# A change to a kernel

A Trainium2 kernel in raw Bass. Each change is traced through the code before it is run; then its result is given, and at the end why.

## The inputs

The reference program's inputs, by name, type and shape:

~~~text
x: float32 [3125, 64]
src: int32 [53125]
dst: int32 [53125]
edge_attr_16: float32 [53125, 16]
L0_gnn_W1: float32 [64, 64]
L0_gnn_b1: float32 [64]
L0_gnn_W2: float32 [64, 64]
L0_gnn_b2: float32 [64]
L0_gnn_gamma: float32 [64]
L0_gnn_beta: float32 [64]
L1_gnn_W1: float32 [64, 256]
L1_gnn_b1: float32 [256]
L1_gnn_W2: float32 [256, 256]
L1_gnn_b2: float32 [256]
L1_gnn_W3: float32 [256, 64]
L1_gnn_b3: float32 [64]
L2_gnn_enc_W: float32 [64, 64]
L2_gnn_enc_b: float32 [64]
L2_gnn_msg_W1: float32 [3, 144, 64]
L2_gnn_msg_b1: float32 [3, 64]
L2_gnn_msg_W2: float32 [3, 64, 64]
L2_gnn_msg_b2: float32 [3, 64]
L2_gnn_gru_Wih: float32 [3, 64, 192]
L2_gnn_gru_Whh: float32 [3, 64, 192]
L2_gnn_gru_bih: float32 [3, 192]
L2_gnn_gru_bhh: float32 [3, 192]
L2_gnn_ro_W1: float32 [64, 64]
L2_gnn_ro_b1: float32 [64]
L2_gnn_ro_W2: float32 [64, 64]
L2_gnn_ro_b2: float32 [64]
L3_gnn_W1: float32 [64, 64]
L3_gnn_a_src1: float32 [64]
L3_gnn_a_dst1: float32 [64]
L3_gnn_b1: float32 [64]
L3_gnn_W2: float32 [64, 64]
L3_gnn_a_src2: float32 [64]
L3_gnn_a_dst2: float32 [64]
L3_gnn_b2: float32 [64]
~~~

## The kernel

This version passes the check below. Parts that the changes do not touch are left out, as marked.

~~~python
from contextlib import ExitStack
import concourse.bass as bass
from concourse import mybir
F32 = mybir.dt.float32
I32 = mybir.dt.int32
I16 = mybir.dt.int16
BF16 = mybir.dt.bfloat16
F8 = mybir.dt.float8e4
ALU = mybir.AluOpType
ACT = mybir.ActivationFunctionType
AX = mybir.AxisListType
P = 128
N, E, D = 3125, 53125, 64
NT = -(-N // P)
NP = NT * P
COLS, GROUPS = 8, 4
SPAN = COLS * GROUPS
L = -(-E // P)
L = -(-L // SPAN) * SPAN
EP = P * L
NG = L // COLS
TRIPS = L // SPAN
RING, QRING, ERING = 8, 4, 4
W = D + 1
WG = D + 2
WX = D + 3
HID = 256
EF = 16
CH = 512
NC = -(-NP // CH)
# ... lines 31 to 33 left out
NLAYER = 3
# ... lines 35 to 71 left out
def arranged(phase):
# ... lines 73 to 76 left out
    table = {"gin": "sqrt", "gat": "exp"}.get(phase[:3])
    left = [(part, name, c) for c in range(NC) for name in names for part in "FW" if part == "W" or is_filled(name)]
    while left:
# ... lines 80 to 95 left out
        size = min(NT, (c + 1) * CH // P) - c * CH // P
        length = (cost(PRODUCT_COST, name, 0.95) if part == "F" else cost(COST, name, 0.65)) * (0.15 + 0.85 * size * P / CH)
        if needs != table:
            length, table = length + 1.3, needs
# ... lines 100 to 117 left out
class Hot:
    def __init__(self, hot):
        self.hot, self.u = hot, sum(hot)
        self.banks, self.skip = -(-self.u // 2), UMAX - self.u
        self.first = next(j for j in range(GROUPS) if hot[j])
    def cold(self, j):
        return COLS - self.hot[j]
    def places(self):
        out, n = [], 0
        for h in sorted(set(self.hot) - {0}):
            js = [j for j in range(GROUPS) if self.hot[j] == h]
# ... lines 129 to 131 left out
    def columns(self):
        return [j * COLS + COLS - h + x for h, js, _ in self.places() for j in js for x in range(h)]
# ... lines 134 to 139 stand in the diff
        n = len(TILES[q])
        if self.k < 2:
            return TILES[q][n - self.k * KEPT:]
        return TILES[q][int(self.k < 5):n - self.mixes(q)]
    def mixes(self, q):
        return 2 <= self.k < 5 and q == len(TILES) - 1
# ... lines 146 to 149 left out
TILES = [range(0, 7), range(7, 13), range(13, 19), range(19, NT)]
UMAX = 12
HOT, LAST = Hot((3, 3, 3, 3)), Hot((0, 0, 3, 3))
MIXED = 64 + 3 * EF
KEPT = 3
KEEPING = 2
SOURCED = 5
STEP, TOP, PEAK = 4194304.0, 1024.0, 32.0
PASSES = ([Pass(0, HOT, LAST), Pass(1, HOT, LAST)] + [Pass(2 + l, HOT, LAST) for l in range(NLAYER)]
# ... lines 159 to 168 left out
EBANK = 6
COMBOS = [(0, 0), (0, 1), (0, 2), (1, 0), (1, 1), (1, 2), (2, 0), (2, 1)]
# ... lines 171 to 183 left out
class Chain:
    def __init__(self, eng, sem):
        self.eng, self.sem, self.n = eng, sem, 0
    def link(self, ins):
        ins.then_inc(self.sem, 1)
        self.n += 1
        self.eng.wait_ge(self.sem, self.n)
    def mark(self, ins):
        ins.then_inc(self.sem, 1)
        self.n += 1
        return self.n
def build(nc, a, out):
    with ExitStack() as ctx:
        ctx.enter_context(nc.allow_non_contiguous_dma(reason="a few columns of one value per partition"))
        def sb(name, shape, dt=F32):
            return ctx.enter_context(nc.sbuf_tensor(name, shape, dt))
# ... lines 200 to 214 left out
        big = sb("big", [P, 8 * NP])
        PLACE = {0: 0, 2: 1, 3: 2, 4: 3, 5: 4, 7: 5, 6: 6, 1: 7}
        FM = [big[:, PLACE[k] * NP:(PLACE[k] + 1) * NP] for k in range(8)]
        spans = sb("spans", [P, NP])
        src_i = sb("src_i", [P, L], I32)
        dst_f = sb("dst_f", [P, L + 1])
# ... lines 221 to 224 left out
        xN = sb("xN", [P, NT, D])
        nodes = sb("nodes", [P, NT * (W + WG)])
        yN = nodes[:, 0:NT * W].rearrange("p (t d) -> p t d", t=NT)
        gN = nodes[:, NT * W:].rearrange("p (t d) -> p t d", t=NT)
# ... lines 229 to 234 left out
        mixed = nodes[:, 0:UMAX * P // 2].bitcast(BF16)
        beyond = NT * 3 * D // 2
        src_hot = [sb("src_hot", [P, UMAX * P], I16)[:], FM[7][:, beyond:beyond + UMAX * P // 2].bitcast(I16)]
# ... lines 238 to 244 stand in the diff
        ones = sb("ones", [P, 1])
        node_i = sb("node_i", [P, NT], I32)
# ... lines 247 to 249 left out
        first = sb("first", [P, NT])
# ... lines 251 to 265 left out
        below = sb("below", [P, 2])
# ... lines 267 to 297 left out
        w_e_parts = sb("w_e_parts", [P, 3, NLAYER * D], BF16)
# ... lines 299 to 309 left out
        gwx = sb("gwx", [D, 2, WX])
# ... lines 311 to 317 stand in the diff
            size = UMAX * P
            if way.k:
                return [mixed if way.mixes(len(TILES) - 1) and t == NT - 1 else eighths(t * size, size) for t in range(NT)]
            small = [t for q in range(len(TILES)) for t in way.by_scalar(q)]
            large = [t for q in range(len(TILES)) for t in way.by_vector(q)]
            return [eighths(small.index(t) * size, size) if t in small else
                    eighths((len(small) + 2 * large.index(t)) * size, 2 * size).bitcast(BF16) for t in range(NT)]
        def needed(way, tile):
            return tile[:, way.most.skip * P:]
        def made_tiles(way, q):
            size, n = UMAX * P, len(way.by_scalar(q))
            first = KEPT * q if way.k == 0 else way.by_scalar(q).start
            return eighths(first * size, n * size).bitcast(I16)
        def fed_tiles(way, q):
            size = UMAX * P
# ... lines 333 to 342 stand in the diff
        dst_i = gN.rearrange("p t d -> p (t d)")[:, 2 * L:3 * L - 14].bitcast(I32)
        dst_tail = ad_e[:].rearrange("p l o -> p (l o)")[:, 0:14].bitcast(I32)
        ps = ctx.enter_context(nc.psum_tensor("ps", [P, 8, 512], F32))
# ... lines 346 to 349 left out
        rows_ready, rows_in, rows_used = sem("rows_ready"), sem("rows_in"), sem("rows_used")
# ... lines 351 to 356 left out
        split_ready, numbered = sem("split_ready"), sem("numbered")
        src_hot_in = [sem(f"src_hot_in{s}") for s in range(2)]
        hot_ready, hot_used = sem("hot_ready"), sem("hot_used")
        hot_kept, hot_fed = ([sem(f"{name}{q}") for q in range(len(TILES))] for name in ("hot_kept", "hot_fed"))
# ... lines 361 to 374 left out
        sums_in = [sem(f"sums_in{c}") for c in range(NC)]
# ... lines 376 to 390 left out
        src_d, dst_d, x_d, ef_d = a["src"], a["dst"], a["x"], a["edge_attr_16"]
# ... lines 392 to 397 stand in the diff
        def chunk_of(table, c):
            return table.rearrange("(t p) d -> p t d", p=P)[:, tiles(c).start:tiles(c).stop]
        def chunk(x, c, width=D):
            return x[:, tiles(c).start:tiles(c).stop, 0:width]
        def rows_of(k, g):
            return ringG[:, slot_of(k, g), 0:COLS * PASSES[k].width]
# ... lines 404 to 459 left out
        def _(sp):
# ... lines 461 to 485 left out
            def load_hot_edges(l, i):
# ... lines 487 to 491 left out
                for h, js, n in unit.places():
                    for x in range(3):
                        rows, from_row = slice(64 + x * EF, 64 + (x + 1) * EF), COMBOS.index((x, 0)) * EF
# ... lines 495 to 527 left out
            def feed_piece(k, i, q):
                way, m = PASSES[k], k * TRIPS + i
                if i == 0:
                    sp.wait_ge(bank_done, BANKS_BEFORE[k])
                elif q < len(TILES) - 1:
                    sp.wait_ge(hot_used, (len(TILES) - 1) * (m - 1) + q + 1)
                else:
                    sp.wait_ge(bank_done, BANKS_BEFORE[k] + i * way.banks)
                sp.dma_start(fed_tiles(way, q), kept[q][i * P:(i + 1) * P, (way.fed(q).start - TILES[q].start) * UMAX * P // 2:
                                                                 (way.fed(q).stop - TILES[q].start) * UMAX * P // 2]
                             ).then_inc(hot_fed[q], 16)
            def feed_unit(k, i):
                for q in range(len(TILES)):
                    feed_piece(k, i, q)
# ... lines 542 to 560 left out
            sp.dma_start(first_d[0:NP].rearrange("(t p) o -> p (t o)", p=P), first[:]).then_inc(first_out, 16)
            sp.dma_start(first_d[NP:NP + 1], tail[P - 1:P, 1:2]).then_inc(first_out, 16)
            def load_first():
                sp.wait_ge(first_out, 32)
                sp.dma_start(nxt[:], first_d[1:NP + 1].rearrange("(t p) o -> p (t o)", p=P)).then_inc(first_in, 16)
                row = first_d.rearrange("n o -> (n o)")
                sp.dma_start(FM[1], row[0:NP].partition_broadcast(P)).then_inc(first_in, 16)
                sp.dma_start(FM[6], row[1:NP + 1].partition_broadcast(P)).then_inc(first_in, 16)
# ... lines 569 to 572 left out
            for k, (_, y) in enumerate(COMBOS):
                sp.dma_start(w_e_mix[k * EF:(k + 1) * EF], w_e_parts[k * EF:(k + 1) * EF, y]).then_inc(w_e_in, 16)
            next_sources(1)
            for c in range(NC):
# ... lines 577 to 583 stand in the diff
            for i in range(TRIPS):
                trip(1, i)
# ... lines 586 to 590 left out
            for l in range(NLAYER):
                next_sources(2 + l)
                for g in range(ERING):
                    load_edges(l, g)
                for c in range(NC):
# ... lines 596 to 608 stand in the diff
                load_hot_edges(l, 1)
# ... lines 610 to 620 stand in the diff
                for i in range(TRIPS):
                    trip(5 + l, i)
            for c in range(0, NC, 2):
                store(sp, c)
            sp.wait_ge(out_done, 16 * NC)
        @block.gpsimd
        def _(pool):
            def made(ins, n):
                ins.then_inc(consts_made, 1)
# ... lines 630 to 636 left out
            def gather_group(k, g):
                way, s, j = PASSES[k], slot_of(k, g), g % GROUPS
                table = x_d if k == 0 else tab[k][:, :]
# ... lines 640 to 646 left out
            def gather_pass(k):
                if k:
                    pool.wait_ge(table_out, 16 * NC * k)
                for g in range(NG):
                    gather_group(k, g)
            def gather_sums(k):
                for s in range(RING):
                    pool.wait_ge(slot_open[s], 16 * ((k + 1) * NG // RING + (s < (k + 1) * NG % RING)))
                source, width = (sums, D) if k < 5 else (sums_w, WG)
                for c in range(NC):
                    for t in tiles(c):
                        gather(gN[:, t, 0:width], source[:, :], end_i[:, t:t + 1]).then_inc(sums_in[c], 16)
# ... lines 659 to 673 left out
            for l in range(NLAYER):
# ... lines 675 to 678 left out
                pool.wait_ge(qtable_out, 16 * NC * (l + 1))
# ... lines 680 to 682 left out
            for l in range(2):
# ... lines 684 to 689 left out
                pool.wait_ge(adtab_out, 16 * NC * (l + 1))
# ... lines 691 to 694 left out
        def _(act):
            def evict(k, i, banks=None):
                way, m, unit = PASSES[k], k * TRIPS + i, PASSES[k].unit(i)
                banks = range(unit.banks) if banks is None else banks
                if m and banks.start == 0:
                    act.wait_ge(parts_used, m)
                if i == 0 and 2 <= k < 5 and banks.start == 0:
# ... lines 702 to 712 stand in the diff
                size, first = UMAX * P // 2, way.by_scalar(q).start - TILES[q].start
                act.wait_ge(lent_ready, len(TILES) * (k * TRIPS + i) + q + 1)
                act.dma_start(kept[q][i * P:(i + 1) * P, first * size:(first + len(way.by_scalar(q))) * size],
                              made_tiles(way, q)).then_inc(hot_kept[q], 16)
            def make_lent(k, i, q):
                way, m = PASSES[k], k * TRIPS + i
                if k < KEEPING and (i or q):
# ... lines 720 to 722 left out
                if k < KEEPING and i:
                    act.wait_ge(hot_kept[q], 16 * (k * TRIPS + i))
                if i == 0:
                    if q == 0 and k == 0:
                        act.wait_ge(numbered, 1)
                    elif q == 0:
                        act.wait_ge(bank_done, BANKS_BEFORE[k])
                        if k >= 2:
                            act.wait_ge(*done(f"pq{k - 2}", NC - 1))
# ... lines 732 to 735 left out
                for t in way.by_scalar(q):
                    ins = nc.scalar.activation(needed(way, hot_of(way)[t]), needed(way, src_hot[m % 2]),
                                               ACT.Abs_reciprocal_sqrt, bias=node_minus[:, t:t + 1], scale=STEP, saturate=False)
                ins.then_inc(lent_ready, 1)
            def zero_starts(g):
                act.dma_start(q_g[:, g * ZERO_W:(g + 1) * ZERO_W], zeros[:, 0:ZERO_W]).then_inc(zeros_out, 16)
            def clip(l, g):
                act.wait_ge(edge_summed, l * NG + g + 1)
                nc.scalar.activation(rows_of(2 + l, g), rows_of(2 + l, g), ACT.Relu).then_inc(clipped, 1)
            def weigh(l, g):
# ... lines 746 to 748 left out
                rows = rows_of(5 + l, g).rearrange("p (u d) -> p u d", d=WG)
                at = g * COLS + 1
                nc.scalar.copy(rows[:, :, 0], running_max[:, at:at + COLS]).then_inc(weighted, 1)
# ... lines 752 to 784 left out
            def drain(out_ap, in_ap, fn, bias=0.0):
                return nc.scalar.activation(out_ap, in_ap, fn, bias=bias)
            def run_wave(phase, work):
                for name, c in wave(phase):
                    if WHO[name] == "A":
                        if is_filled(name):
                            act.wait_ge(*FILL(name, c))
                        work[name](c, cols(c)).then_inc(done_a, 1)
            def bank(c, lo=0, hi=D):
                n = cols(c)
                return ps[lo:hi, c, 0:n.stop - n.start]
            def turn_to(array, rows=D):
                return lambda c, n: drain(array[0:rows, n], bank(c, 0, rows), ACT.Copy)
            def deviation(out_ap, squares):
                return nc.scalar.activation(out_ap, squares, ACT.Sqrt, bias=eps[:], scale=1.0 / D)
            def std(prev):
                def go(c, n):
                    act.wait_ge(*done(prev, c))
                    t = tiles(c)
                    return deviation(rstd[:, t.start:t.stop], stat[:, t.start:t.stop])
                return go
# ... lines 806 to 812 left out
            def attention_table(c, n):
# ... lines 814 to 825 left out
            act.dma_start(sums_w[EP:EP + 1, :], zeros[0:1, 0:WG]).then_inc(zeros_out, 16)
            act_pass(0)
            act.wait_ge(weights_in, 16 * len(weight_loads))
            for q in range(len(TILES)):
                act.wait_ge(hot_kept[q], 16 * TRIPS)
# ... lines 831 to 837 left out
            for l in range(2):
                nc.scalar.copy(gwx[:, l, 0:1], ps[0:D, 6, 4 * l:4 * l + 1])
                ins = nc.scalar.copy(gwx[:, l, W:WX], ps[0:D, 6, 4 * l + 1:4 * l + 3])
            ins.then_inc(prep_drained, 1)
            nc.scalar.activation(bn[:, 3:4], eps[0:D], ACT.Sqrt)
            run_wave("gin0", {
                "l0_T": turn_to(FM[0]),
                "l0_w1": lambda c, n: drain(FM[1][0:D, n], bank(c), ACT.Relu, c0[:, 0:1]),
                "l0_w2": lambda c, n: drain(FM[2][0:D, n], bank(c), ACT.Identity, c0[:, 1:2])})
# ... lines 847 to 854 left out
            for q in range(len(TILES)):
                act.wait_ge(hot_kept[q], 16 * TRIPS * KEEPING)
            run_wave("gin1", {
                "l1_T": turn_to(FM[0]),
                "l1_w1a": lambda c, n: drain(FM[1][:, n], bank(c, 0, P), ACT.Relu, c1[:, 0:1]),
                "l1_w1b": lambda c, n: drain(FM[2][:, n], bank(c, 0, P), ACT.Relu, c1[:, 1:2]),
                "l1_w2a": lambda c, n: drain(FM[3][:, n], bank(c, 0, P), ACT.Relu, c1[:, 2:3]),
                "l1_w2b": lambda c, n: drain(FM[4][:, n], bank(c, 0, P), ACT.Relu, c1[:, 3:4]),
                "l1_std": std("l1_back"), "l2_T": turn_to(FM[1])})
            for l in range(NLAYER):
                act_pass(2 + l)
                if l == 0:
                    run_wave("enc", {"enc": lambda c, n: drain(STATE[:, n], bank(c, D, P), ACT.Identity, enc_b[D:P])})
                def gates(c, n, l=l):
                    drain(FM[4][D:P, n], bank(c), ACT.Sigmoid, b_z[0:D, l, 0:1])
                    return drain(FM[3][D:P, n], bank(c, D, P), ACT.Sigmoid, b_r[D:P, l, 0:1])
                def new_value(c, n, l=l):
                    act.wait_ge(*done(f"cell{l}", c))
                    return drain(FM[5][D:P, n], FM[5][D:P, n], ACT.Tanh, b_n[D:P, l, 0:1])
                run_wave(f"gru{l}", {
# ... lines 875 to 881 stand in the diff
                nc.scalar.activation(tail_max[:, 1:2], tail_max[:, 1:2], ACT.Exp).then_inc(tail_scale, 1)
                def node_weights(c, n, l=l):
                    act.wait_ge(*done(f"gtop{l}", c))
                    t = tiles(c)
                    drain(gap3[:, t.start:t.stop], gap3[:, t.start:t.stop], ACT.Exp).then_inc(node_weighted, 1)
                    act.wait_ge(node_weighted, l * NC + c + 1)
                    for x in t:
                        nc.scalar.activation(yN[:, x, 0:D], yN[:, x, 0:D], ACT.Copy, scale=gap3[:, x, 2:3])
                    for j, x in enumerate(t):
                        ins = nc.scalar.activation(before_part[:, x, :], ps[:, c, j * P:j * P + W], ACT.Copy,
                                                   scale=gap3[:, x, 1:2])
# ... lines 893 to 899 stand in the diff
                store(act, c)
        @block.vector
        def _(v):
            chain = Chain(v, vchain)
            link = chain.link
            def wide(value, width=D):
                return value.unsqueeze(2).to_broadcast([P, value.shape[1], width])
# ... lines 907 to 910 left out
            def run_wave(phase, work):
                for name, c in wave(phase):
                    if WHO[name] == "V":
                        work[name](c).then_inc(done_v, 1)
                        v.wait_ge(*done(name, c))
            def split_rows(split, rest, table, w):
                link(v.tensor_scalar(split[:, :, 0:w], table, PEAK, None, ALU.mult))
# ... lines 918 to 933 stand in the diff
            def start_piece(i, q):
# ... lines 935 to 938 left out
                elif i:
                    v.wait_ge(bank_done, i * PASSES[0].banks)
            def make_tile(i, q, x):
                way = PASSES[0]
                if x < len(way.by_vector(q)):
                    t = way.by_vector(q)[x]
                    ins = v.tensor_scalar(hot_of(way)[t], src_hot[i % 2], node_f[:, t:t + 1],
                                          1.0 / PEAK, ALU.is_equal, ALU.mult)
                    if x == len(way.by_vector(q)) - 1:
                        ins.then_inc(hot_ready, 1)
# ... lines 949 to 957 left out
                                ).then_inc(mixed_ready, 1)
# ... lines 959 to 964 stand in the diff
                    for s in range(s0 + unit.first, s0 + GROUPS):
                        v.wait_ge(slot_open[s], 16 * stores_before(k, first_g))
                for h, js, n in unit.places():
# ... lines 968 to 974 stand in the diff
                c = g * COLS + u
                return v.scalar_tensor_tensor(now, before if u == 0 else source[:, (u - 1) * D:u * D],
                                              same[:, c:c + 1], now, ALU.mult, ALU.add)
            def before_of(k, g):
                w = PASSES[k].width
                return zero_row[:, 0:w] if g == 0 else rows_of(k, g - 1)[:, (COLS - 1) * w:]
            def pooled_trip(k, i, beside=None):
                ahead = i + 2 if k == 0 and i + 2 < TRIPS else None
                for j in range(GROUPS):
# ... lines 984 to 987 left out
                    rows = rows_of(k, g)
                    v.wait_ge(gathered[s], 16 * GATHERED[k * NG + g])
                    for u in range(COLS):
# ... lines 991 to 995 left out
                        ins = running(k, g, u, rows, before_of(k, g))
                        if u < COLS - 1:
                            row_done = chain.mark(ins)
                        else:
                            ins.then_inc(summed, 1)
# ... lines 1001 to 1007 left out
            def message_trip(l, i):
                k = 2 + l
                for j in range(GROUPS):
# ... lines 1011 to 1016 left out
                    rows, q = rows_of(k, g), ringQ[:, g % QRING, :]
# ... lines 1018 to 1021 left out
                    v.tensor_tensor(rows[:, 0:n], rows[:, 0:n], ps[:, EBANK + g % 2, 0:n], ALU.add).then_inc(edge_added, 1)
# ... lines 1023 to 1027 left out
                    for x in range(COLS + AHEAD):
# ... lines 1029 to 1039 left out
                        ins = running(k, g, u, rows, before_of(k, g))
# ... lines 1041 to 1047 left out
            def attend_trip(l, i):
                k = 5 + l
                for j in range(GROUPS):
# ... lines 1051 to 1055 left out
                    rows = rows_of(k, g).rearrange("p (u d) -> p u d", d=WG)
                    both = pair[:, g % 2]
# ... lines 1058 to 1066 left out
                    for u in range(COLS):
# ... lines 1068 to 1072 left out
                        ins = v.scalar_tensor_tensor(rows[:, u, 1:WG], before, expo[:, g % 2, 0, u:u + 1],
# ... lines 1074 to 1117 left out
            def node_sums(name, k, extra):
                def go(c):
                    v.wait_ge(sums_in[c], 16 * len(tiles(c)) * (k + 1))
                    v.wait_ge(*FILL(name, c))
# ... lines 1122 to 1126 left out
            def message_table(l):
                def go(c):
                    v.wait_ge(*FILL(f"pq{l}", c))
# ... lines 1130 to 1165 left out
            link(v.tensor_copy(below[:, 0:1], dst_f[:, 0:1]))
            link(v.memset(below[0:1, 0:1], -1.0))
            link(v.tensor_scalar(tmp[:, 0:1], beside[:, 1:2], 0.0, BIG, ALU.is_lt, ALU.mult))
# ... lines 1169 to 1176 stand in the diff
            link(v.tensor_tensor(flag[:, 2:3], dst_f[:, 0:1], dst_f[:, L - 1:L], ALU.is_equal))
            link(v.tensor_tensor(flag[:, 3:4], flag[:, 0:1], flag[:, 1:2], ALU.mult))
            link(v.tensor_tensor(flag[:, 3:4], flag[:, 3:4], flag[:, 2:3], ALU.mult))
            v.tensor_scalar(flag[:, 4:5], flag[:, 3:4], BIG, -BIG, ALU.mult, ALU.add).then_inc(pens_ready, 1)
            def count_row(t):
                v.wait_ge(rows_in, t + 1)
                link(v.tensor_scalar(running_max[:, 1:L + 1], ps[:, 6 + t % 2, 0:L], node_f[:, t:t + 1], 0.0, ALU.is_lt,
                                     ALU.add, accum_out=count[:, t:t + 1]))
                v.tensor_copy(edge_row[:, t:t + 1], ps[:, 6 + t % 2, L:L + 1]).then_inc(rows_used, 1)
# ... lines 1186 to 1210 left out
            v.tensor_tensor(w_e_parts[:, 2], w_e[:], w_e_parts[:, 1], ALU.subtract).then_inc(w_e_split, 1)
# ... lines 1212 to 1225 left out
            v.scalar_tensor_tensor(spans[:], FM[6], tail[:, 1:2], FM[1], ALU.is_gt, ALU.mult).then_inc(prep_done, 1)
# ... lines 1227 to 1246 left out
            v.tensor_tensor(bn[:, 7:8], c0[:, 3:4], bn[:, 6:7], ALU.subtract).then_inc(bn_scale_ready, 1)
            run_wave("gin0_end", {"l0_back": onto_x("l0_back"), "l0_spread": squared("l0"), "l0_norm": norm("l0", xN)})
            split_table(1, xN[:])
            for i in range(TRIPS):
                pooled_trip(1, i)
                if i < 8:
# ... lines 1253 to 1259 left out
                    v.tensor_tensor(ef_parts[:, 2], raw, ef_parts[:, 1], ALU.subtract).then_inc(ef_split, 1)
            v.wait_ge(table_out, 16 * NC)
            run_wave("gin1", {"l1_carry": node_sums("l1_carry", 1, add_x), "l1_back": back("l1_back", b13[:]),
                              "l1_norm": norm("l1", xN), "pq0": message_table(0), "split0": split_chunk})
            for l in range(NLAYER):
# ... lines 1265 to 1274 left out
                v.tensor_copy(gN[:, :, D], deg[:]).then_inc(deg_ready, 1)
                def cell(c, l=l):
                    v.wait_ge(*FILL(f"cell{l}", c))
# ... lines 1278 to 1283 left out
                def state(c, l=l):
# ... lines 1285 to 1287 left out
                    link(v.tensor_tensor(h, h, x, ALU.subtract))
                    link(v.tensor_tensor(h, h, FM[4][D:P, n], ALU.mult))
                    return v.tensor_tensor(h, h, x, ALU.add)
                run_wave(f"gru{l}", {f"cell{l}": cell, f"state{l}": state, f"pq{l + 1}": message_table(l + 1),
                                     "l2_back": back("l2_back"), "l2_norm": norm("l2", xN)})
# ... lines 1293 to 1299 stand in the diff
                for i in range(TRIPS):
                    attend_trip(l, i)
                v.sem_inc(maxima_ready, 1)
# ... lines 1303 to 1331 left out
                def attend(c, l=l):
                    v.wait_ge(*done(f"gexp{l}", c))
                    t = slice(tiles(c).start, tiles(c).stop)
                    y, rows = chunk(yN, c), gN[:, t, 1:WG]
# ... lines 1336 to 1346 left out
            v.sem_inc(spread_ready, 1)
# ... lines 1348 to 1353 left out
        def _(pe):
            pe.wait_ge(consts_made, 7)
            def run_wave(phase, work):
                names = [name for name, _ in PHASES[phase]]
                for name, c in products(phase):
                    k = names.index(name)
                    if k:
                        pe.wait_ge(*done(names[k - 1], c))
                    work[name](c).then_inc(filled, 1)
            def carries(tails, width=D):
                def go(c):
                    for j, t in enumerate(tiles(c)):
                        mm = pe.matmul(ps[:, c, j * P:j * P + width], spans[:, t * P:(t + 1) * P], tails,
# ... lines 1367 to 1369 left out
            def turn(source, width=D):
                def go(c):
                    for j, t in enumerate(tiles(c)):
                        mm = pe.transpose(ps[0:width, c, j * P:(j + 1) * P], source[:, t, 0:width], ident[:])
                    return mm
                return go
# ... lines 1376 to 1379 left out
            def gathered_turned(l):
                def go(c):
                    pe.wait_ge(sums_in[c], 16 * len(tiles(c)) * (3 + l))
                    for j, t in enumerate(tiles(c)):
                        mm = pe.matmul(ps[0:W, c, j * P:(j + 1) * P], gN[:, t, 0:W], ident[:], start=False,
# ... lines 1385 to 1387 left out
            def last_layer(c):
                for j, t in enumerate(tiles(c)):
                    for x in range(2):
                        mm = pe.matmul(ps[:, c, j * P:j * P + D], FM[3 + x][:, t * P:(t + 1) * P], w13[:, x, :],
                                       start=(x == 0), stop=(x == 1))
                return mm
            def product(pairs, rows=D):
                def go(c):
                    n = cols(c)
                    for q, (wt, x) in enumerate(pairs):
                        mm = pe.matmul(ps[0:rows, c, 0:n.stop - n.start], wt, x[:, n], start=(q == 0),
# ... lines 1399 to 1401 left out
            def node_product(x, wt, width):
                def go(c):
                    for j, t in enumerate(tiles(c)):
                        mm = pe.matmul(ps[:, c, j * P:j * P + width], x[:, t * P:(t + 1) * P], wt, start=True,
                                       stop=True)
                    return mm
                return go
            def settle():
# ... lines 1410 to 1417 stand in the diff
                    pe.wait_ge(hot_fed[q], at(16, (k - 1) * TRIPS * 16 + 16))
                if way.by_scalar(q):
                    pe.wait_ge(lent_ready, at(len(TILES), k * TRIPS * len(TILES) + q + 1))
                if way.mixes(q):
# ... lines 1422 to 1426 left out
                banks = [range(b, b + 1) for b in range(unit.banks)] if by_bank else [range(unit.banks)]
# ... lines 1428 to 1442 stand in the diff
                if q < len(TILES) - 1:
                    mm.then_inc(hot_used, 1)
            def trip_of(i):
                return lambda times, plus: i * times + plus
            def fetch_unit(k, at, first=False, last=False):
                for q in range(len(TILES)):
                    fetch_piece(k, at, q, first, last)
            def edge_products(l, s, bank, loaded, added, columns):
# ... lines 1451 to 1453 left out
                for u in range(columns):
                    mm = pe.matmul(ps[:, EBANK + bank, u * D:(u + 1) * D], ringE[:, s, u * P:(u + 1) * P],
                                   w_e_mix[:, l * D:(l + 1) * D], start=True, stop=True)
                mm.then_inc(edge_product, 1)
            def message_pass(l):
# ... lines 1459 to 1474 left out
                for q in range(len(TILES)):
                    fetch_piece(k, trip_of(TRIPS - 1), q, last=True)
# ... lines 1477 to 1483 stand in the diff
            pe.wait_ge(rows_ready, 1)
# ... lines 1485 to 1492 stand in the diff
                    row_product(n * GROUPS + q)
# ... lines 1494 to 1504 left out
            for l in range(2):
                mm = pe.transpose(ps[0:D, 7, (1 + l) * D:(2 + l) * D], gw[:, l, :], ident[0:D, 0:D])
            mm.then_inc(prep_filled, 1)
# ... lines 1508 to 1518 left out
            pe.wait_ge(summed, NG)
# ... lines 1520 to 1526 stand in the diff
            fetch_unit(1, trip_of(TRIPS - 1), last=True)
            pe.wait_ge(summed, 2 * NG)
            run_wave("gin1", {
                "l1_carry": carries(last_row_of(1)), "l1_T": turn(yN),
                "l1_w1a": product([(w11[:, 0:P], FM[0][0:D])], P), "l1_w1b": product([(w11[:, P:HID], FM[0][0:D])], P),
                "l1_w2a": product([(w12[:, 0, 0:P], FM[1]), (w12[:, 1, 0:P], FM[2])], P),
                "l1_w2b": product([(w12[:, 0, P:HID], FM[1]), (w12[:, 1, P:HID], FM[2])], P),
                "l1_back": last_layer, "l2_T": turn(xN), "pq0": node_product(FM[1][0:D], ew_pq[:], 2 * D)})
# ... lines 1535 to 1541 stand in the diff
                pe.wait_ge(summed, (3 + l) * NG)
                if l == 0:
                    run_wave("enc", {"enc": product([(enc_w[:], FM[1][0:D])], P)})
                    pe.wait_ge(*done("enc", NC - 1))
                open_sums(l)
                pe.wait_ge(deg_ready, l + 1)
# ... lines 1548 to 1560 stand in the diff
                fetch_unit(k, trip_of(TRIPS - 1), last=True)
                pe.wait_ge(maxima_ready, l + 1)
                pe.transpose(ps[0:1, 7, 0:P], running_max[:, L:L + 1], ident[:]).then_inc(maxima_turned, 1)
                pe.wait_ge(carries_ready, l + 1)
                pe.transpose(ps[:, 7, 0:1], car_row[:, 1, :], ones[0:1, :]).then_inc(carries_turned, 1)
                pe.wait_ge(tails_ready, l + 1)
# ... lines 1567 to 1573 stand in the diff
    import concourse.bacc as bacc
    from concourse.bass_utils import run_bass_kernel_spmd as run
# ... lines 1576 to 1578 left out
    arrays["x"] = np.concatenate([x, np.zeros((NP - N, D), x.dtype)])
    arrays["src"] = np.concatenate([src, np.zeros(EP - E, src.dtype)]).reshape(P, L)
# ... lines 1581 to 1592 left out
~~~

## The check

Each version is built for the chip and then run in the instruction-level simulator with its race detector on. The run must end, and the outputs must be finite and agree with the reference within bounds. A version can fail by a data race, a semaphore race, a deadlock, NaN or inf, wrong values, a read of memory that it has not written, or a refusal by the build. The simulator fills memory that was never written with NaN and refuses most reads of bytes that still belong to an earlier tile.

## Change 1, to the kernel above

~~~diff
--- before.py
+++ after.py
@@ -134,6 +134,7 @@
 class Pass:
     def __init__(self, k, most, last, width=D):
         self.k, self.most, self.last, self.width, self.banks = k, most, last, width, most.banks
+        self.fetched = min(width, W)
     def unit(self, i):
         return self.last if i == TRIPS - 1 else self.most
     def fed(self, q):
@@ -238,7 +239,7 @@
         hot_stage = nodes[:, 0:TRIPS * UMAX].bitcast(I32)
         hot_stage_h = nodes[:, TRIPS * UMAX:TRIPS * UMAX * 3 // 2].bitcast(I16)
         zero_row = sb("zero_row", [P, WG])
-        opener = sb("opener", [P, 256 + 3 * WG], BF16)
+        opener = sb("opener", [P, 6 * W], BF16)
         q_row = sb("q_row", [P, NLAYER, D])
         ad_row = sb("ad_row", [P, 2, 2])
         ident = sb("ident", [P, P])
@@ -311,7 +312,7 @@
         g_a = sb("g_a", [D, 2, 3])
         g_b0, g_b1 = sb("g_b0", [D, 1]), sb("g_b1", [P, D])
         def split_of(way):
-            return FM[7].bitcast(BF16)[:, 0:NT * 3 * way.width].rearrange("p (t j) -> p t j", t=NT)
+            return FM[7].bitcast(BF16)[:, 0:NT * 3 * way.fetched].rearrange("p (t j) -> p t j", t=NT)
         def eighths(at, size):
             return big[:, 0:5 * NP].bitcast(F8)[:, at:at + size]
         def hot_of(way):
@@ -333,10 +334,10 @@
             return eighths(way.fed(q).start * size, len(way.fed(q)) * size).bitcast(I16)
         def parts_of(way):
             home = edge_side if way.k == 0 else FM[6]
-            return home[:, 0:UMAX * 3 * way.width].rearrange("p (u k d) -> p u k d", k=3, d=way.width)
+            return home[:, 0:UMAX * 3 * way.fetched].rearrange("p (u k d) -> p u k d", k=3, d=way.fetched)
         def rest_of(way):
             home = edge_side[:]
-            return home[:, 0:NT * way.width].rearrange("p (t d) -> p t d", d=way.width)
+            return home[:, 0:NT * way.fetched].rearrange("p (t d) -> p t d", d=way.fetched)
         ef_raw = [edge_side[:, n * EIGHTH:(n + 1) * EIGHTH] for n in range(2)]
         ef_parts = ringE.rearrange("p s n -> p (s n)")[:, 0:3 * EIGHTH].rearrange("p (k n) -> p k n", k=3)
         zeros = gN.rearrange("p t d -> p (t d)")[:, 0:2 * L]
@@ -392,6 +393,9 @@
         FILL = lambda name, c: (filled, FILLED_AT[name, c])
         STATE = FM[1][D:P]
         pq = FM[6].rearrange("p (t d) -> p t d", t=NT)
+        upto, marks = (FM[1].bitcast(BF16)[:, x * NP:(x + 1) * NP] for x in range(2))
+        dst_at = (3 * KEPT + KEPT + 2 * (NT - 4 * KEPT)) * UMAX * P // 4
+        dst_parts = big[:, dst_at:dst_at + L + 1].bitcast(BF16).rearrange("p (x n) -> p x n", x=2)
         turned = FM[2][:, 0:3 * D]
         enc_wide = FM[2][:, 3 * D:3 * D + P]
         before_part = FM[7][:, 0:NT * W].rearrange("p (t d) -> p t d", d=W)
@@ -577,7 +581,7 @@
                 sp.wait_ge(*done("l0_norm", c))
                 sp.dma_start(chunk_of(tab[1], c), chunk(xN, c)).then_inc(table_out, 16)
             feed_unit(1, 0)
-            sp.wait_ge(split_ready, 2)
+            sp.wait_ge(split_ready, len(TILES) * 2)
             load_features(0)
             load_features(1)
             feed_unit(1, 1)
@@ -596,13 +600,17 @@
                     sp.wait_ge(*done(f"pq{l}", c))
                     sp.dma_start(chunk_of(tab[2 + l], c), chunk(pq, c)).then_inc(table_out, 16)
                     sp.dma_start(chunk_of(qtab[l], c), chunk(pq, c, 2 * D)[:, :, D:]).then_inc(qtable_out, 16)
-                if l == 0:
-                    for q in range(len(TILES)):
-                        sp.wait_ge(hot_kept[q], 16 * TRIPS * KEEPING)
+                    if c == NC - 3:
+                        sp.wait_ge(*FILL(f"agg{l - 1}" if l else "l1_w2b", NC - 1))
+                        for q in range(2):
+                            sp.wait_ge(hot_kept[q], 16 * TRIPS * KEEPING)
+                            feed_piece(2 + l, 0, q)
                 load_hot_edges(l, 0)
-                feed_unit(2 + l, 0)
+                for q in range(2, len(TILES)):
+                    sp.wait_ge(hot_kept[q], 16 * TRIPS * KEEPING)
+                    feed_piece(2 + l, 0, q)
                 sp.wait_ge(q_scattered, 16 * NT * (l + 1))
-                sp.wait_ge(split_ready, 3 + l)
+                sp.wait_ge(split_ready, len(TILES) * (3 + l))
                 for g in range(QRING):
                     load_starts(l, g)
                 feed_unit(2 + l, 1)
@@ -610,11 +618,19 @@
                 for i in range(TRIPS):
                     trip(2 + l, i, l)
             for l in range(2):
+                if l:
+                    feed_unit(5 + l, 0)
                 for c in range(NC):
                     sp.wait_ge(*done(f"gh{l}", c))
                     sp.dma_start(chunk_of(tab[5 + l], c), chunk(gN, c, WG)).then_inc(table_out, 16)
                     sp.dma_start(chunk_of(adtab[l], c), chunk(adN, c, 2)).then_inc(adtab_out, 16)
-                feed_unit(5 + l, 0)
+                    if l == 0 and c == NC - 4:
+                        sp.wait_ge(*FILL("agg2", NC - 1))
+                        feed_piece(5, 0, 0)
+                    if l == 0 and c == NC - 2:
+                        sp.wait_ge(*FILL("l2_back", NC - 1))
+                        for q in range(1, len(TILES)):
+                            feed_piece(5, 0, q)
                 sp.wait_ge(ad_scattered, 16 * NT * (l + 1))
                 sp.dma_start(ad_e[:].rearrange("p l o -> p (l o)"), ad_g).then_inc(ad_in, 16)
                 feed_unit(5 + l, 1)
@@ -702,11 +718,12 @@
                     act.wait_ge(q_scattered, 16 * NT * (k - 1))
                     act.wait_ge(qtable_out, 16 * NC * (k - 1))
                     act.wait_ge(table_out, 16 * NC * k)
+                size = 3 * way.fetched
                 for b in banks:
                     n = min(2, unit.u - 2 * b)
                     act.wait_ge(bank_done, BANKS_BEFORE[k] + i * way.banks + b + 1)
                     nc.scalar.copy(parts_of(way)[:, 2 * b:2 * b + n].rearrange("p u k d -> p u (k d)"),
-                                   ps[:, b, :].rearrange("p (u x) -> p u x", u=2)[:, 0:n, 0:3 * way.width]
+                                   ps[:, b, 0:2 * size].rearrange("p (u x) -> p u x", u=2)[:, 0:n]
                                    ).then_inc(evicted, 1)
             def keep_piece(k, i, q):
                 way = PASSES[k]
@@ -875,7 +892,7 @@
                     f"T{l}": turn_to(FM[0], W), f"agg{l}": lambda c, n: drain(FM[1][0:D, n], bank(c), ACT.Copy),
                     f"rz{l}": gates, f"tanh{l}": new_value,
                     "ro1": lambda c, n: drain(FM[2][0:W, n], bank(c, 0, W), ACT.Relu, c_ro[:, 0:1]),
-                    "l2_std": std("l2_back"), "gT0": turn_to(FM[0]), "gh0": attention_table})
+                    "l2_std": std("l2_back"), "gT0": turn_to(FM[4]), "gh0": attention_table})
             for l in range(2):
                 act_pass(5 + l)
                 act.wait_ge(tail_gap, l + 1)
@@ -893,7 +910,7 @@
                     return ins
                 run_wave(f"gat{l}", {
                     f"gexp{l}": node_weights, "l3_square": square("gmix1"),
-                    "gT1": lambda c, n: drain(FM[0][0:D, n], bank(c), ACT.Relu, g_b0[:]), "gh1": attention_table})
+                    "gT1": lambda c, n: drain(FM[4][0:D, n], bank(c), ACT.Relu, g_b0[:]), "gh1": attention_table})
             act.wait_ge(spread_ready, 1)
             deviation(rstd[:], stat[:]).then_inc(spread_done, 1)
             for c in range(1, NC, 2):
@@ -918,16 +935,27 @@
                 link(v.scalar_tensor_tensor(rest, table, PEAK, split[:, :, 0:w], ALU.mult, ALU.subtract))
                 link(v.tensor_copy(split[:, :, w:2 * w], rest))
                 return v.tensor_tensor(split[:, :, 2 * w:], rest, split[:, :, w:2 * w], ALU.subtract)
+            def mixed_weights(k):
+                return v.tensor_copy(split_of(PASSES[k])[64:MIXED, NT - 1].rearrange("p (y d) -> p y d", d=D),
+                                     w_e_parts[64:MIXED, :, (k - 2) * D:(k - 1) * D])
             def split_table(k, table):
-                way = PASSES[k]
-                w, split, rest = way.width, split_of(way), rest_of(way)
-                if k != 2:
-                    link(split_rows(split, rest, table, w))
-                if way.mixes(len(TILES) - 1):
-                    link(v.tensor_copy(split[64:MIXED, NT - 1].rearrange("p (y d) -> p y d", d=D),
-                                       w_e_parts[64:MIXED, :, (k - 2) * D:(k - 1) * D]))
-                v.tensor_copy(opener[:, 0:3 * w], split[:, 0]).then_inc(split_ready, 1)
-                v.wait_ge(split_ready, k + 1)
+                way, parts = PASSES[k], len(TILES)
+                w, split, rest = way.fetched, split_of(way), rest_of(way)
+                if k == 2:
+                    link(mixed_weights(k))
+                    v.tensor_copy(opener[:, 0:3 * w], split[:, 0]).then_inc(split_ready, parts)
+                else:
+                    for q, t in enumerate(TILES):
+                        t = slice(t.start, t.stop)
+                        ins = split_rows(split[:, t], rest[:, t], table[:, t], w)
+                        if way.mixes(q):
+                            link(ins)
+                            ins = mixed_weights(k)
+                        if q == 0:
+                            link(ins)
+                            ins = v.tensor_copy(opener[:, 0:3 * w], split[:, 0])
+                        ins.then_inc(split_ready, 1)
+                v.wait_ge(split_ready, parts * (k + 1))
             def split_chunk(c):
                 way, t = PASSES[2], slice(tiles(c).start, tiles(c).stop)
                 return split_rows(split_of(way)[:, t], rest_of(way)[:, t], chunk(pq, c), way.width)
@@ -959,6 +987,7 @@
             def take_products(k, i):
                 way, unit, first_g = PASSES[k], PASSES[k].unit(i), i * GROUPS
                 part, w, s0 = parts_of(way)[:, 0:unit.u], way.width, slot_of(k, first_g)
+                got = way.fetched
                 v.wait_ge(evicted, OPEN + BANKS_BEFORE[k] + i * way.banks + unit.banks)
                 link(v.tensor_tensor(part[:, :, 1], part[:, :, 1], part[:, :, 2], ALU.add))
                 if stores_before(k, first_g):
@@ -968,7 +997,10 @@
                     step = js[1] - js[0] if len(js) > 1 else 1
                     to = ringG[:, s0 + js[0]:s0 + js[-1] + 1:step, (COLS - h) * w:COLS * w]
                     both, lead = (part[:, n:n + h * len(js), x].rearrange("p (j h) d -> p j h d", h=h) for x in (1, 0))
-                    link(v.tensor_tensor(to.rearrange("p j (h d) -> p j h d", d=w), both, lead, ALU.add))
+                    to = to.rearrange("p j (h d) -> p j h d", d=w)
+                    link(v.tensor_tensor(to[:, :, :, 0:got], both, lead, ALU.add))
+                    if got < w:
+                        link(v.memset(to[:, :, :, got:w], 1.0))
                 v.sem_inc(parts_used, 1)
             def running(k, g, u, source, before):
                 now = source[:, u * D:(u + 1) * D]
@@ -1169,8 +1201,10 @@
             link(v.tensor_tensor(below[:, 1:2], beside[:, 1:2], tmp[:, 0:1], ALU.add))
             link(v.tensor_scalar(spans[:], FM[6], below[:, 0:1], None, ALU.is_gt))
             pooled_trip(0, 2)
-            link(v.tensor_scalar(FM[1], FM[6], below[:, 1:2], None, ALU.is_gt))
-            v.tensor_tensor(spans[:], spans[:], FM[1], ALU.subtract).then_inc(rows_ready, 1)
+            link(v.tensor_scalar(upto, FM[6], below[:, 1:2], None, ALU.is_gt))
+            link(v.tensor_copy(dst_parts[:, 0], dst_f[:]))
+            link(v.tensor_tensor(dst_parts[:, 1], dst_f[:], dst_parts[:, 0], ALU.subtract))
+            v.tensor_tensor(marks, spans[:], upto, ALU.subtract).then_inc(rows_ready, 1)
             pooled_trip(0, 3)
             link(v.tensor_tensor(flag[:, 0:1], beside[:, 0:1], dst_f[:, 0:1], ALU.is_equal))
             link(v.tensor_tensor(flag[:, 1:2], beside[:, 1:2], dst_f[:, L - 1:L], ALU.is_equal))
@@ -1293,7 +1327,7 @@
             for l in range(2):
                 k = 5 + l
                 v.wait_ge(*done(f"gh{l}", NC - 1))
-                split_table(k, gN)
+                split_table(k, gN[:, :, 0:W])
                 v.wait_ge(ad_in, 16 * (l + 1))
                 v.wait_ge(ad_row_in, 16 * (l + 1))
                 link(v.tensor_tensor_scan(ad_e[:, :, 0], same[:], ad_e[:, :, 0], ad_row[:, l, 0:1], ALU.mult, ALU.add))
@@ -1410,8 +1444,10 @@
                 pe.sem_inc(unit_open, 1)
             def fetch_piece(k, at, q, first=False, last=False):
                 way, unit = PASSES[k], PASSES[k].last if last else PASSES[k].most
-                split, n = split_of(way), 3 * way.width
+                split, n = split_of(way), 3 * way.fetched
                 hot = [tile[:, unit.skip * P:] for tile in hot_of(way)]
+                if first:
+                    pe.wait_ge(split_ready, len(TILES) * k + q + 1)
                 if way.by_vector(q):
                     pe.wait_ge(hot_ready, at(len(TILES), q + 1))
                 if way.fed(q):
@@ -1428,15 +1464,15 @@
                 for some in banks:
                     for t in TILES[q]:
                         for u in range(2 * some.start, min(unit.u, 2 * some.stop)):
-                            b, to = u // 2, u % 2 * 256
+                            b, to = u // 2, u % 2 * n
                             pair, closes = 2 * b + 1 < unit.u, u % 2 or u == unit.u - 1
                             opens = t == 0 and to == 0
                             if opens and not first:
                                 pe.wait_ge(evicted, at(way.banks, OPEN + BANKS_BEFORE[k] - way.banks + b + 1))
                                 settle()
                             wide, rows = opens and pair, MIXED if way.mixes(q) and t == NT - 1 else P
-                            mm = pe.matmul(ps[:, b, 0:256 + n] if wide else ps[:, b, to:to + n],
-                                           hot[t][0:rows, u * P:(u + 1) * P], opener[:, 0:256 + n] if wide else split[0:rows, t],
+                            mm = pe.matmul(ps[:, b, 0:2 * n] if wide else ps[:, b, to:to + n],
+                                           hot[t][0:rows, u * P:(u + 1) * P], opener[:, 0:2 * n] if wide else split[0:rows, t],
                                            start=opens, stop=bool(t == NT - 1 and closes))
                             if t == NT - 1 and closes:
                                 mm.then_inc(bank_done, 1)
@@ -1477,7 +1513,6 @@
                     single(NG - GROUPS - 2 + q)
                 for g in range(NG - 2, NG):
                     single(g)
-            pe.wait_ge(split_ready, 1)
             fetch_unit(0, trip_of(0), True)
             with pe.Fori(1, COUNT_FROM + 1) as i:
                 fetch_unit(0, trip_of(i))
@@ -1485,8 +1520,10 @@
             def row_product(t):
                 if t >= 2:
                     pe.wait_ge(rows_used, t - 1)
-                pe.matmul(ps[:, 6 + t % 2, 0:L + 1], spans[:, t * P:(t + 1) * P], dst_f[:], start=True, stop=True
-                          ).then_inc(rows_in, 1)
+                for x in range(2):
+                    mm = pe.matmul(ps[:, 6 + t % 2, 0:L + 1], marks[:, t * P:(t + 1) * P], dst_parts[:, x], start=(x == 0),
+                                   stop=(x == 1))
+                mm.then_inc(rows_in, 1)
             for n in range(COUNT_TRIPS):
                 for q in range(len(TILES)):
                     fetch_piece(0, trip_of(COUNT_FROM + 1 + n), q)
@@ -1520,7 +1557,6 @@
             run_wave("gin0", {"l0_carry": carries(last_row_of(0)), "l0_T": turn(yN),
                               "l0_w1": product([(w01[:], FM[0][0:D])]), "l0_w2": product([(w02[:], FM[1][0:D])])})
             run_wave("gin0_end", {"l0_back": node_product(FM[1][0:D], centre[:], D)})
-            pe.wait_ge(split_ready, 2)
             fetch_unit(1, trip_of(0), True)
             with pe.Fori(1, TRIPS - 1) as i:
                 fetch_unit(1, trip_of(i))
@@ -1535,7 +1571,7 @@
             for c in range(NC):
                 pe.wait_ge(*done("pq0", c))
             for l in range(NLAYER):
-                pe.wait_ge(split_ready, 3 + l)
+                pe.wait_ge(split_ready, len(TILES) * (2 + l) + 1)
                 if l == 0:
                     pe.wait_ge(w_e_in, 16 * len(COMBOS))
                 message_pass(l)
@@ -1548,13 +1584,12 @@
                 work = {f"T{l}": gathered_turned(l), f"agg{l}": product([(w_m2[:, l, :], FM[0][0:W])]),
                         f"rz{l}": product([(w_rz[:, l, :], FM[1])], P), f"cell{l}": product([(w_n[:, l, :], FM[1])], P),
                         "ro1": product([(ro1[D:P], STATE)], W), "l2_back": node_product(FM[2][0:W], ro2[:], D),
-                        "gT0": turn(xN), "gh0": node_product(FM[0][0:D], gwx[:, 0, :], WX)}
+                        "gT0": turn(xN), "gh0": node_product(FM[4][0:D], gwx[:, 0, :], WX)}
                 if l < NLAYER - 1:
                     work[f"pq{l + 1}"] = node_product(STATE, w_pq[D:P, l + 1, :], 2 * D)
                 run_wave(f"gru{l}", work)
             for l in range(2):
                 k = 5 + l
-                pe.wait_ge(split_ready, k + 1)
                 fetch_unit(k, trip_of(0), True)
                 with pe.Fori(1, TRIPS - 1) as i:
                     fetch_unit(k, trip_of(i))
@@ -1567,7 +1602,7 @@
                 for c in range(NC):
                     mm = carries(tails[:], W + 2)(c)
                 mm.then_inc(carried, 1)
-                run_wave(f"gat{l}", {"gT1": turn(yN), "gh1": node_product(FM[0][0:D], gwx[:, 1, :], WX)})
+                run_wave(f"gat{l}", {"gT1": turn(yN), "gh1": node_product(FM[4][0:D], gwx[:, 1, :], WX)})
 _LAID_OUT = ("x", "src", "dst", "edge_attr_16")
 def kernel(**inputs):
     import numpy as np
~~~

### Trace

1. The diff in order.
- `Pass.fetched = min(width, W)`: 64 for D passes, 65 for the WG passes.
- `opener` shrinks to 6*65 = 390 bf16. `split_of`, `parts_of`, `rest_of` use `fetched`.
- New names: `upto` and `marks` (FM[1] as bf16), and `dst_parts` in `big`.
- sp: `split_ready` thresholds times 4, and pieces for passes 2 to 6 fed earlier.
- `evict` reads `ps[:, b, 0:2*size]`.
- gT0, gT1, gh0 and gh1 move from FM[0] to FM[4].
- `split_table` works piece by piece, and `mixed_weights` is split out.
- `take_products` adds a memset of 1.0.
- Row marks become bf16 and `dst_f` becomes a bf16 pair; `row_product` issues two matmuls.
- PE: the `split_ready` wait moves into `fetch_piece`, and halves pack at `n` instead of 256.

2. Constants. NT = 25, NP = 3200, NC = 7, L = 416, TRIPS = 13, NG = 52. The pieces hold 7, 6, 6 and 6 tiles. One tile is 12*128 = 1536 bytes.

3. PSUM packing. For D, n = 192 and the wide output is 0:384; for the attention passes n = 195 and it is 0:390. Both fit 512 columns. At t = 0, u even, the wide matmul writes split[:,0] in the first half and the opener's tail in the second; u odd then adds at `to = n`. The wide write sets the bits of both halves, so the Trainium skill's PSUM page has the second half accumulate on what the opener put there, which must be zero. `tensor_copy(opener[:, 0:3*w], ...)` writes only 0:192 or 0:195, and widths never shrink between passes. The clear of the tail is in left-out lines. Unit sizes are 12 and 6, so each bank has a pair. The eviction view `(u x)` with x = n matches.

4. Does the attention table lose a column? Only 65 columns are multiplied; the last is then `memset(to[:, :, :, got:w], 1.0)`. Column 65 of WG feeds `rows[:, u, 1:WG]` beside the 64 features, the place of a softmax denominator. Every edge column selects one source, so a constant column comes back as 1. The line that fills column 65 of gN is left out. For D passes got = w and no memset is issued. The memset is linked before `v.sem_inc(parts_used, 1)` and follows the `slot_open` waits.

5. Split counts. Pass 0 raises `split_ready` to 1, 2, 3, 4; pass 1 to 8; k = 2 adds 4 at once, giving 12; k = 3: 16; k = 4: 20; k = 5: 21..24; k = 6: 28. PE with `first` waits for 4k+q+1: 1..4 at k = 0, 21..24 at k = 5. `message_pass` waits for 9, 13, 17, each reached only by its own pass. sp waits for 8 and then 12, 16, 20: complete splits. In q = 0 the last split instruction is linked before the opener copy, and the copy carries the increment, so PE sees both. In q = 3 of k = 3 the split is linked before `mixed_weights` overwrites rows 64:112 of tile 24. Good.

6. Can overlapping splits race with eviction? `rest_of` and `parts_of` share `edge_side` at k = 0, and pq lies in FM[6] with parts at k = 3. ACT evicts after `bank_done`, which comes at t = 24, hence after the q = 3 wait. All split reads are finished by then. It closes.

7. `dst_parts`. `dst_at` = (9+3+26)*1536/4 = 14592 words. Pass 0 tiles take 12*1536 + 13*3072 = 58368 bytes = 14592 words exactly. The end is 14592+417 = 15009, under 5*NP = 16000. Later passes use only 25*1536 = 38400 bytes. So no hot tile overlaps. Other early users of that part of FM[5] are not printed.

8. Precision of the rows. Node ids below 4096: the bf16 high part leaves a remainder of at most 8. Even a column L as large as 127*416 = 52832 leaves at most 128, exact in bf16. Marks are 0 or 1. Two products accumulated in fp32 restore the integer, with start on x = 0 only. The increment sits on the second matmul.

9. `marks` in FM[1]. 2*3200 bf16 fill the 3200 words. `upto` and both dst parts are linked before `rows_ready`. PE reads marks during later pooled trips, where the old code left FM[1] free. The next printed writer is `load_first`, after `first_out`; `first` comes from counts behind `rows_in`, so row products are done. It closes on the printed lines.

10. Early feeds for k = 2..4 at c = 4. q = 0 writes tiles 1..6, words 384..2688, in FM[0]. q = 1 writes tiles 8..12, words 3072..4992, reaching FM[2] to its word 1792. For l = 0, `FILL("l1_w2b", 6)` means w2b has read FM[1] and FM[2]; w1 read FM[0] earlier. For l > 0, `agg{l-1}` was the FM[0] reader, and FM[2] serves `ro1` only in the last gru. `hot_kept` is waited to 16*26. Is it a deadlock? Neither fill depends on a later sp instruction.

11. Early feeds for k = 5. Piece 0 covers words 0..2688, FM[0]; agg2 filled at chunk 6 closes that. Is FM[0] still wanted by gT0? It moved to FM[4][0:D]. Pieces 1..3 cover words 2688..9600: FM[0], FM[2], FM[3]. l2_back at chunk 6 reads FM[2] last, and each chunk reaches it through cell, tanh, state and ro1, so FM[3] is finished. FM[4] starts at word 9600, exactly past tile 24, and gates hold only rows D:P. sp's waits sit after gh0 chunks 3 and 5; l2_back does not need those tables.

12. `feed_unit(6, 0)` now runs during gat0 with only `bank_done` of pass 5. gT1 and gh1 use FM[4]; before_part is FM[7]; the printed gat code touches gap3, yN, gN and spans. No printed reader of FM[0], FM[2] or FM[3] remains. Some gat lines are left out. hot_fed thresholds keep their order.

13. Legality. bf16 operands on both sides of the row product are legal; 195-element rows start on 2-byte multiples, which the SBUF page of the Trainium skill allows. `then_inc(split_ready, parts)` adds 4 from a Vector instruction; the Trainium skill's key constraints speak of compute semaphores by 1, which leaves some doubt, though `sem_inc` and waits stay consistent.

14. Weighing. No printed line gives a fault. The riskiest new access is the early feed of FM[0], FM[2] and FM[3] for pass 5, closed by `sp.wait_ge(*FILL("l2_back", NC - 1))`. The remaining risk is an unseen scratch use of FM[0..3], FM[1] or FM[5], which would show as a race. The forecast is a pass.

Verdict before the run: it passes the check (chance of passing: 77 in 100).

### Result

The version passed the check. It also gave the right result on a Trainium2 chip.

## Why change 1 passed

A near version failed with a semaphore race:

~~~text
SemaphoreRace: PE (I-33343) waits for semaphore $125 split_ready >= 9, which can be met by DVE (I-17574) (incremented it to 9) and also by DVE (I-17575) (incremented it to 10), DVE (I-17576) (incremented it to 11): on hardware the wait may pass after either.
~~~

From that version to this one:

~~~diff
--- before.py
+++ after.py
@@ -936,23 +936,23 @@
                 link(v.tensor_copy(split[:, :, w:2 * w], rest))
                 return v.tensor_tensor(split[:, :, 2 * w:], rest, split[:, :, w:2 * w], ALU.subtract)
+            def mixed_weights(k):
+                return v.tensor_copy(split_of(PASSES[k])[64:MIXED, NT - 1].rearrange("p (y d) -> p y d", d=D),
+                                     w_e_parts[64:MIXED, :, (k - 2) * D:(k - 1) * D])
             def split_table(k, table):
                 way, parts = PASSES[k], len(TILES)
                 w, split, rest = way.fetched, split_of(way), rest_of(way)
-                for q, t in enumerate(TILES):
-                    t = slice(t.start, t.stop)
-                    if k != 2:
+                if k == 2:
+                    link(mixed_weights(k))
+                    v.tensor_copy(opener[:, 0:3 * w], split[:, 0]).then_inc(split_ready, parts)
+                else:
+                    for q, t in enumerate(TILES):
+                        t = slice(t.start, t.stop)
                         ins = split_rows(split[:, t], rest[:, t], table[:, t], w)
-                    if way.mixes(q):
-                        if k != 2:
+                        if way.mixes(q):
                             link(ins)
-                        ins = v.tensor_copy(split[64:MIXED, NT - 1].rearrange("p (y d) -> p y d", d=D),
-                                            w_e_parts[64:MIXED, :, (k - 2) * D:(k - 1) * D])
-                    if q == 0:
-                        if k != 2:
+                            ins = mixed_weights(k)
+                        if q == 0:
                             link(ins)
-                        ins = v.tensor_copy(opener[:, 0:3 * w], split[:, 0])
-                    if k == 2 and 0 < q < parts - 1:
-                        v.sem_inc(split_ready, 1)
-                    else:
+                            ins = v.tensor_copy(opener[:, 0:3 * w], split[:, 0])
                         ins.then_inc(split_ready, 1)
                 v.wait_ge(split_ready, parts * (k + 1))
@@ -1572,4 +1572,5 @@
                 pe.wait_ge(*done("pq0", c))
             for l in range(NLAYER):
+                pe.wait_ge(split_ready, len(TILES) * (2 + l) + 1)
                 if l == 0:
                     pe.wait_ge(w_e_in, 16 * len(COMBOS))
~~~

The weak place is pass 2. Its split is already done by `split_chunk`, so `split_table` only has `mixed_weights` and the opener copy to issue, yet `split_ready` must climb by `len(TILES)`, from 8 to 12. Here the first is linked, then `v.tensor_copy(opener[:, 0:3 * w], split[:, 0]).then_inc(split_ready, parts)` adds all 4 on completion of the copy. Any wait for 9 to 12 can therefore be met by that one increment alone, after both writes.

The near version gave the copy 9 and then ran two bare `v.sem_inc(split_ready, 1)`, for 10 and 11. The message names I-17574 (9), I-17575 (10) and I-17576 (11) as able to meet PE's wait for 9; by their order and values these are the copy and the two `sem_inc`, since pass 1 closes at 8 and the last count, 12, rides on the mixed-weights copy. The Trainium skill's PSUM page gives the rule: a sequencer instruction waits only for earlier ones to be dispatched, not completed. So a `sem_inc` could release PE while the copy still writes `opener`, which the opening matmul reads. The other line that differs, `pe.wait_ge(split_ready, len(TILES) * (2 + l) + 1)`, does not remove this race: beside the near version's bare `sem_inc`, a wait for 9 would be open to the same early release. Near version on the chip: not run.

The other passes raise the semaphore only by `ins.then_inc(split_ready, 1)` on Vector engine instructions, a strict FIFO, and `v.wait_ge(split_ready, parts * (k + 1))` closes each pass.

The trace in hindsight. The forecast was right. Step 5 decided it: its counts recompute (8, 12, 16, 20, 21 to 24, 28), and it saw that k = 2 adds 4 at once. It did not say why a single completion increment matters, namely that increments from bare `sem_inc` are not ordered with the copy. Steps 3, 4, 9 and 12 rested in part on left-out lines: the clearing of the opener's tail, the fill of column 65, other users of FM[1] and the gat lines. The pass and the right result on the chip settle those doubts, and also step 13's doubt about an increment of 4 from a Vector instruction.

To carry over. When one semaphore is split into per-piece counts and some pieces have no work, check that the filler counts ride on the completion of the producing instruction or of a later compute instruction on its engine, or come after a wait for it or an explicit drain; a bare `sem_inc` with no such wait or drain before it is not ordered with that completion.
